# Two-step graph layer with top-p attention, neighbour diffusion and layer norm

A Trainium2 kernel in Tile, and a series of changes to it. Each change is traced through the code, then its result is given.

The kernel runs two steps over 26 row tiles of 128 nodes. In each step, generators for weights, measuring, settling, gathering, diffusing and finishing are advanced one `next` at a time by strings of letters, seven substeps to a round. Attention weights of a tile are made in four column sections through `ps_l`, kept in one of the `es` buffers, transposed through `ps_t` and summed against the node rows in `ps_a`, while `diffuse` sums neighbour rows in `ps_r`. The first step's end writes the second step's keys into `after` and its node rows into `xw`. Tracked dependencies guard every buffer, and the closing loop chains the instructions of the tensor, scalar and vector engines from the first round on, and those of GPSIMD from the second step on, in the order of the text.

## The kernel

This version passes the check below. Parts that the changes do not touch are left out, as marked.

~~~python
import math
from contextlib import ExitStack
import concourse.bass as bass
import concourse.tile as tile
from concourse import mybir
from concourse.masks import make_identity
from concourse._compat import with_exitstack
F32 = mybir.dt.float32
I32 = mybir.dt.int32
I16 = mybir.dt.int16
U8 = mybir.dt.uint8
AF = mybir.ActivationFunctionType
ALU = mybir.AluOpType
AX = mybir.AxisListType
PSUM = bass.MemoryType.PSUM
P = 128
N = 3327
D = 256
DA = 64
NT = (N + P - 1) // P
NP = NT * P
ND = D // P
TOP_P = 0.9
LN_EPS = 1e-5
SCALE = 1.9
BITS = 27
FIRST = 2.0 ** -7
# ... lines 28 to 42 left out
):
    nc = tc.nc
    const = ctx.enter_context(tc.tile_pool(name="const", bufs=1))
    nodes = ctx.enter_context(tc.tile_pool(name="nodes", bufs=1))
    epool = ctx.enter_context(tc.tile_pool(name="e", bufs=4))
    scan = ctx.enter_context(tc.tile_pool(name="scan", bufs=1))
    adjp = ctx.enter_context(tc.tile_pool(name="adjp", bufs=2))
    tpool = ctx.enter_context(tc.tile_pool(name="tpool", bufs=2))
    row = ctx.enter_context(tc.tile_pool(name="row", bufs=2))
    small = ctx.enter_context(tc.tile_pool(name="small", bufs=4))
    ps_l = ctx.enter_context(tc.tile_pool(name="ps_l", bufs=2, space=PSUM))
    ps_t = ctx.enter_context(tc.tile_pool(name="ps_t", bufs=2, space=PSUM))
    ps_a = ctx.enter_context(tc.tile_pool(name="ps_a", bufs=1, space=PSUM))
    ps_r = ctx.enter_context(tc.tile_pool(name="ps_r", bufs=1, space=PSUM))
    ps_m = ctx.enter_context(tc.tile_pool(name="ps_m", bufs=2, space=PSUM))
    x0 = nodes.tile([P, NT, D + 1], F32, tag="x0", name="x0")
    xf1 = nodes.tile([P, NT, D], F32, tag="xf1", name="xf1")
    xa1 = nodes.tile([P, NT, D + 1], F32, tag="xa1", name="xa1")
    kT = nodes.tile([DA, NP], F32, tag="kT", name="kT")
    rrs = nodes.tile([P, NT], F32, tag="rrs", name="rrs")
# ... lines 63 to 67 left out
    ident = const.tile([P, P], F32, tag="ident", name="ident")
    make_identity(nc, ident)
    w1 = const.tile([P, ND, DA], F32, tag="w1", name="w1")
    w3 = const.tile([P, ND, DA], F32, tag="w3", name="w3")
    w2 = const.tile([DA, DA], F32, tag="w2", name="w2")
# ... lines 73 to 75 left out
    u1 = const.tile([P, 2, ND, D], F32, tag="u1", name="u1")
    u2 = const.tile([P, 2, ND, D], F32, tag="u2", name="u2")
    gam = const.tile([P, D], F32, tag="gam", name="gam")
    bet = const.tile([P, D], F32, tag="bet", name="bet")
# ... lines 80 to 86 left out
    mhalf = const.tile([P, 1], F32, tag="mhalf", name="mhalf")
    nc.gpsimd.memset(mhalf, -0.5)
    def mean_rstd(rows):
        st = small.tile([P, 6], F32, tag="bn", name="st")
        mv = small.tile([P, 2], F32, tag="mv", name="mv")
        rstd = small.tile([P, 1], F32, tag="rstd", name="rstd")
# ... lines 93 to 97 left out
    def transposed(rows):
        pt = ps_t.tile([P, 4, P], F32, tag="pt", name="pt")
        for c in range(ND):
            nc.tensor.transpose(pt[:, c, :], rows[:, c * P : (c + 1) * P], ident)
        xT = row.tile([P, ND, P], F32, tag="xT", name="xT", bufs=4)
        nc.scalar.copy(xT, pt[:, :ND, :])
        return xT
    def weights(xa, t, z):
        xT = transposed(xa[:, t, :D])
        pq = ps_m.tile([P, D], F32, tag="pm", name="pq")
        for c in range(ND):
            nc.tensor.matmul(pq[:DA, :P], w1[:, c, :], xT[:, c, :], start=c == 0, stop=c == ND - 1)
        q1 = row.tile([DA, P], F32, tag="q1", name="q1")
        nc.scalar.copy(q1, pq[:DA, :P])
        pq2 = ps_m.tile([P, D], F32, tag="pm", name="pq2")
        nc.tensor.matmul(pq2[:DA, :P], w2, q1, start=True, stop=True)
        qT = row.tile([DA, P], F32, tag="qT", name="qT")
        nc.scalar.copy(qT, pq2[:DA, :P])
        e = epool.tile([P, NP], F32, tag="e", name="e")
        for j in range(0, NP, 512):
            w = min(512, NP - j)
            pl = ps_l.tile([P, 512], F32, tag="pl", name="pl")
            nc.tensor.matmul(pl[:, :w], qT, kT[:, j : j + w], start=True, stop=True)
            nc.scalar.copy(e[:, j : j + w], pl[:, :w])
        bias = small.tile([P, 1], F32, tag="bias", name="bias")
        nc.vector.tensor_reduce(bias, e[:, :N], AX.X, ALU.max, negate=True)
        nc.vector.tensor_scalar(bias, bias, math.log(SCALE), None, ALU.add)
        nc.scalar.activation(e[:, :N], e[:, :N], AF.Exp, bias=bias, accum_out=z)
        nc.gpsimd.memset(e[:, N:NP], 0.0)
        return e
    def nucleus(es, z):
        n = len(es)
        thr = small.tile([P, 2], F32, tag="thr", name="thr")
        cand = small.tile([P, 2], F32, tag="cand", name="cand")
        ncand = small.tile([P, 2], F32, tag="ncand", name="ncand")
        over = small.tile([P, 2], F32, tag="over", name="over")
        cnt = small.tile([P, 2], F32, tag="cnt", name="cnt")
        mass = small.tile([P, 2], F32, tag="mass", name="mass")
        low = small.tile([P, 2], I32, tag="low", name="low")
# ... lines 137 to 139 left out
        for k in range(BITS - 1, -1, -1):
            nc.vector.tensor_scalar(ncand, cand, -1.0, None, ALU.mult)
            for a in range(n):
                ja = scan.tile([P, NP], U8, tag="ja", name="ja")
                nc.scalar.activation(ja, es[a], AF.Relu, bias=ncand[:, a : a + 1],
                                     accum_out=over[:, a : a + 1])
                jv = scan.tile([P, NP], U8, tag="jv", name="jv")
# ... lines 147 to 154 left out
        rc = small.tile([P, 2], F32, tag="rc", name="rc")
        nc.vector.reciprocal(rc, cand)
        nc.vector.tensor_scalar(ncand, cand, -1.0, None, ALU.mult)
        lim = small.tile([P, 2], F32, tag="lim", name="lim")
        for a in range(n):
# ... lines 160 to 163 left out
            eq = scan.tile([P, NP], U8, tag="jv", name="eq")
            nc.vector.tensor_scalar(eq, e, cand[:, c], None, ALU.is_equal)
            nth = scan.tile([P, NP], I16, tag="nth", name="nth")
# ... lines 167 to 173 left out
    def attend(e, xa, dst):
        pa = ps_a.tile([P, D + 1], F32, tag="pa", name="pa")
        for j0 in range(0, NT, 4):
            w = min(4, NT - j0)
            pt = ps_t.tile([P, 4, P], F32, tag="pt", name="pt")
            for j in range(w):
                nc.tensor.transpose(pt[:, j, :], e[:, (j0 + j) * P : (j0 + j + 1) * P], ident)
            eT = tpool.tile([P, 4, P], F32, tag="eT", name="eT", bufs=3)
# ... lines 182 to 185 left out
        ra = small.tile([P, 1], F32, tag="ra", name="ra")
        nc.vector.reciprocal(ra, pa[:, D : D + 1])
        nc.scalar.mul(dst, pa[:, :D], ra)
    def diffuse(xf, t, w, dst):
        pr = ps_r.tile([P, D + 1], F32, tag="pr", name="pr")
        half = NT // 2
        for h in range(2):
            at = adjp.tile([P, half, P], F32, tag="at", name="at")
# ... lines 194 to 198 left out
        if w > D:
            rs = small.tile([P, 1], F32, tag="rs", name="rs")
# ... lines 201 to 208 left out
    def finish(t, xf2, xa2):
        parts = (
            (transposed(xf1[:, t, :]), u1, 0),
            (transposed(xa1[:, t, :D]), u2, 0),
            (transposed(xf2), u1, 1),
            (transposed(xa2), u2, 1),
        )
        pz = ps_m.tile([P, D], F32, tag="pm", name="pz")
        for i, (xT, u, n) in enumerate(parts):
            for c in range(ND):
                nc.tensor.matmul(pz, xT[:, c, :], u[:, n, c, :],
                                 start=i == 0 and c == 0, stop=i == 3 and c == ND - 1)
        y = row.tile([P, D], F32, tag="y", name="y")
        nc.vector.tensor_tensor(y, pz, x0[:, t, :D], ALU.add)
        xr = row.tile([P, D], F32, tag="xr", name="xr")
        nc.sync.dma_start(xr, x[t * P : (t + 1) * P])
        nc.gpsimd.tensor_tensor(xr, xr, bet, ALU.add)
        mean, rstd = mean_rstd(y)
        nc.vector.tensor_scalar(y, y, mean, rstd, ALU.subtract, ALU.mult)
        nc.gpsimd.tensor_tensor(y, y, gam, ALU.mult)
        nc.gpsimd.tensor_tensor(y, y, xr, ALU.add)
        h = min(P, N - t * P)
        nc.sync.dma_start(out[t * P : t * P + h], y[:h])
    groups = [tuple(range(t, min(NT, t + 2))) for t in range(0, NT, 2)]
    for step in range(2):
        xa = (x0, xa1)[step]
        xf = (x0, xf1)[step]
        for t in range(NT):
            xT = transposed(xa[:, t, :D])
            pk = ps_m.tile([P, D], F32, tag="pm", name="pk")
# ... lines 239 to 242 left out
        def start(g):
            z = small.tile([P, 2], F32, tag="z", name="z")
            return z, [weights(xa, t, z[:, i : i + 1]) for i, t in enumerate(groups[g])]
        ready = start(0)
        for g, ts in enumerate(groups):
# ... lines 248 to 251 left out
            for t in ts:
                if step == 0:
                    diffuse(xf, t, D + 1, xf1[:, t, :])
                else:
                    xf2s.append(row.tile([P, D], F32, tag="xf2", name="xf2"))
                    diffuse(xf, t, D, xf2s[-1])
            nucleus(es, z)
            for i, t in enumerate(ts):
                if step == 0:
                    attend(es[i], xa, xa1[:, t, :D])
                else:
                    xa2 = row.tile([P, D], F32, tag="xa2", name="xa2")
# ... lines 264 to 266 left out
BIG = 1.0e30
SEG = 168
NSEG = -(-NP // SEG)
ROUNDS = (5, 6)
PG = (0.72168716, 3.51308980, -3.48705157)
PK = (3.57528079, -2.54929187, 0.86603878)
OFFSET = (18.0, 14.0)
TOPK = 8 * max(ROUNDS)
LNY = 0.25 * math.log(0.72)
SQG, SQK = ((c[0], c[1] / (2 * c[0]), c[2] - c[1] ** 2 / (4 * c[0])) for c in (PG, PK))
HALF = NT // 2
PARTS = -(-NT // 4)
AHEAD = (2, 2)
COUNTED = [t for t in range(NT - 2) if t % 2 == 0]
MADE = 13
HALVES = 9
FIRST = 8 * P
CUT = 4
AD = 4
DIRECT = 4
LIST = 16
KT = DIRECT + 2
IN_ORDER = mybir.DependencyInfo(mybir.DependencyClass.NoSync, mybir.DependencyReason.DATA)
NONE = NP - 1
@with_exitstack
def guess_graph_layer(ctx, tc, x, adj, w1t, w2t, w3t, u1t, u2t, ln_g, ln_b, out, flag):
    nc = tc.nc
    const = ctx.enter_context(tc.tile_pool(name="const", bufs=1))
    nodes = ctx.enter_context(tc.tile_pool(name="nodes", bufs=1))
    scan = ctx.enter_context(tc.tile_pool(name="scan", bufs=1))
    adjp = ctx.enter_context(tc.tile_pool(name="adjp", bufs=3))
    tpool = ctx.enter_context(tc.tile_pool(name="tpool", bufs=3))
    row = ctx.enter_context(tc.tile_pool(name="row", bufs=1))
    dram = ctx.enter_context(tc.tile_pool(name="dram", bufs=1, space=bass.MemoryType.DRAM))
    small = ctx.enter_context(tc.tile_pool(name="small", bufs=4))
    ps_l = ctx.enter_context(tc.tile_pool(name="ps_l", bufs=2, space=PSUM))
    ps_t = ctx.enter_context(tc.tile_pool(name="ps_t", bufs=2, space=PSUM))
    ps_a = ctx.enter_context(tc.tile_pool(name="ps_a", bufs=1, space=PSUM))
    ps_r = ctx.enter_context(tc.tile_pool(name="ps_r", bufs=1, space=PSUM))
    V, G, S, PE = nc.vector, nc.gpsimd, nc.scalar, nc.tensor
# ... lines 307 to 309 left out
    x0 = nodes.tile([P, NT, D], F32, tag="x0", name="x0")
    xw = nodes.tile([P, NT, D], F32, tag="xw", name="xw")
    both = nodes.tile([P, 2, HALF, P], F32, tag="both", name="both")
    after = nodes.tile([P, HALF, P], F32, tag="after", name="after")
# ... lines 314 to 317 left out
    es = [nodes.tile([P, NP], F32, tag=f"e{k}", name=f"e{k}") for k in range(4)]
    es += [x0.rearrange("p t d -> p (t d)")[:, k * NP : (k + 1) * NP] for k in range(2)]
    rrs = nodes.tile([P, NT], F32, tag="rrs", name="rrs")
# ... lines 321 to 324 left out
    ident = const.tile([P, P], F32, tag="ident", name="ident")
    make_identity(nc, ident)
    wk = const.tile([P, ND, 3 * DA], F32, tag="wk", name="wk")
    w1r = w1t.rearrange("(c p) a -> p c a", p=P)
    w3r = w3t.rearrange("(c p) a -> p c a", p=P)
    for k, src in enumerate((w3r, w1r, w3r)):
        nc.scalar.dma_start(wk[:, :, k * DA : (k + 1) * DA], src)
    w2d = const.tile([P, P], F32, tag="w2d", name="w2d")
    for h in range(2):
        for c in range(2):
            nc.sync.dma_start(w2d[h * DA : (h + 1) * DA, c * DA : (c + 1) * DA], w2t)
    u1 = const.tile([P, ND, 2, D], F32, tag="u1", name="u1")
    u2 = const.tile([P, ND, 2, D], F32, tag="u2", name="u2")
    gam = const.tile([P, D], F32, tag="gam", name="gam")
    bet = const.tile([P, D], F32, tag="bet", name="bet")
    uh = es[3][:, : 4 * (2 * D + 1)].rearrange("p (n d) -> p n d", n=4)
    G.memset(uh[:, :, 2 * D :], 1.0)
    for e in (es[0], es[1], es[3]):
        G.memset(e[:, N:NP], 0.0)
    half = const.tile([P, 4], F32, tag="half", name="half")
    for k, c in enumerate((-0.5, 0.5, -1.0, -0.5)):
        G.memset(half[:, k : k + 1], c)
    law = const.tile([P, 7, NT], F32, tag="law", name="law")
    one = const.tile([P, 8], F32, tag="one", name="one")
    for k, c in enumerate((1.0, -1.0, 5.0e-4, SQG[1], SQK[1], math.log(10.0), LNY, 1.0e-12)):
        G.memset(one[:, k : k + 1], c)
    of_s = const.tile([P, 4], F32, tag="of_s", name="of_s")
    for k, c in enumerate((SQG[0], SQG[2], -SQK[0], -SQK[2])):
        G.memset(of_s[:, k : k + 1], c)
    ones = const.tile([P, 1], F32, tag="ones", name="ones")
    G.memset(ones, 1.0)
    fl = const.tile([P, 1], F32, tag="fl", name="fl")
    G.memset(fl, 0.0)
    gsum = const.tile([DA, DA + 1], F32, tag="gsum", name="gsum")
    G.memset(gsum, 0.0)
    krs = const.tile([P, 2, DA + 1], F32, tag="krs", name="krs")
    G.memset(krs[:, :, DA : DA + 1], 1.0)
    upto = const.tile([P, P], F32, tag="upto", name="upto")
# ... lines 363 to 365 left out
    place = const.tile([P, P], F32, tag="place", name="place")
    G.iota(place, pattern=[[1, P]], base=0, channel_multiplier=0, allow_small_or_imprecise_dtypes=True)
    part = const.tile([P, 1], F32, tag="part", name="part")
    G.iota(part, pattern=[[1, 1]], base=0, channel_multiplier=1, allow_small_or_imprecise_dtypes=True)
    back = const.tile([P, NT], F32, tag="back", name="back")
    G.iota(back, pattern=[[-1, NT]], base=NONE, channel_multiplier=-NT, allow_small_or_imprecise_dtypes=True)
    lists = const.tile([P, NT, LIST + 1], F32, tag="lists", name="lists")
    over = const.tile([P, NT], F32, tag="over", name="over")
    index = const.tile([P, NT, DIRECT + 1], I32, tag="index", name="index")
    ax = dram.tile([NT, P, D], F32, tag="ax", name="ax")
    bx = dram.tile([P, NT, D + 1], F32, tag="bx", name="bx")
    vx = dram.tile([P, NT, D], F32, tag="vx", name="vx")
    sx = dram.tile([NT, P, D], F32, tag="sx", name="sx")
    cx = dram.tile([NT, P, KT * P], F32, tag="cx", name="cx")
    qm = const.tile([P, 2, 2 * DA + 2], F32, tag="qm", name="qm")
    rec = const.tile([P, 2, 4, NT], F32, tag="rec", name="rec")
    bb = const.tile([P, TOPK + 1], F32, tag="bb", name="bb")
    G.memset(bb[:, 0:1], 0.0)
    w2x = const.tile([P, P], F32, tag="w2x", name="w2x")
    def spread_of(rows):
        st = small.tile([P, 6], F32, tag="bn", name="st")
        mv = small.tile([P, 2], F32, tag="mv", name="mv")
# ... lines 388 to 390 left out
    def inverse(mv):
        rstd = small.tile([P, 1], F32, tag="rstd", name="rstd")
# ... lines 393 to 395 left out
    def transposed(rows, pt=None, xT=None):
        if pt is None:
            pt = ps_t.tile([P, 4, P], F32, tag="pt", name="pt")
        for c in range(ND):
            PE.transpose(pt[:, c, :], rows[:, c * P : (c + 1) * P], ident)
        if xT is None:
            xT = tpool.tile([P, ND, P], F32, tag="xT", name="xT", bufs=2)
        S.copy(xT, pt[:, :ND, :])
        return xT
    def prep(xT, t):
        j, h = divmod(t, 2)
        pk = ps_t.tile([P, 4, P], F32, tag="pt", name="pk")
        for c in range(ND):
            PE.matmul(pk[:, 0, :], wk[:, c, h * DA : h * DA + P], xT[:, c, :], start=c == 0, stop=c == ND - 1)
        if t in COUNTED:
            for c in range(ND):
                PE.matmul(pk[:, 1, :DA], xT[:, c, :], wk[:, c, :DA], start=c == 0, stop=c == ND - 1)
        kp = (low, high)[h]
        kr = krs[:, t // 2 % 2, :]
        if t in COUNTED:
            S.copy(kr[:, :DA], pk[:, 1, :DA])
        S.copy(after[kp, j, :], pk[kp, 0, :])
        S.copy(query_of(t), pk[query_at(t), 0, :])
        if t not in COUNTED:
            return
        yield
        pg = ps_t.tile([P, 4, P], F32, tag="pt", name="pg")
        PE.matmul(pg[:DA, 0, : DA + 1], kr[:, :DA], kr, start=True, stop=True)
        gt = small.tile([DA, DA + 1], F32, tag="gt", name="gt", bufs=2)
        S.copy(gt, pg[:DA, 0, : DA + 1])
        G.tensor_tensor(gsum, gsum, gt, ALU.add)
    def moments(step, gram):
        gs = small.tile([DA, DA + 1], F32, tag="gs", name="gs", bufs=1)
        n = sum(rows_of(t) for t in COUNTED)
        V.tensor_scalar(gs, gram, 1.0 / n, None, ALU.mult)
        pq = ps_t.tile([P, 4, P], F32, tag="pt", name="pq")
        PE.matmul(pq[:, 0, : DA + 1], w2x[:DA, :], gs, start=True, stop=True)
        V.tensor_copy(qm[:, step, :DA], w2d[:, :DA])
        V.tensor_copy(qm[:, step, DA : DA + 1], pq[:, 0, DA : DA + 1])
        V.tensor_copy(qm[:, step, DA + 1 : 2 * DA + 1], pq[:, 0, :DA])
        V.tensor_scalar(qm[:, step, 2 * DA + 1 :], pq[:, 0, DA : DA + 1], -1.0, None, ALU.mult)
    def project(step, t, queries=True, law=True):
        qp = query_at(t)
        pq = ps_t.tile([P, 4, P], F32, tag="pt", name="pq")
        pm = pq[:, 1:3, :].rearrange("p a b -> p (a b)")[:, : 2 * DA + 2]
        qT = ms = None
        if queries:
            PE.matmul(pq[:, 0, :], w2d[qp, :], query_of(t), start=True, stop=True)
        if law:
            PE.matmul(pm, query_of(t), qm[qp, step, :], start=True, stop=True)
        if queries:
            qT = tpool.tile([P, P], F32, tag="qT", name="qT", bufs=3)
            S.copy(qT, pq[:, 0, :])
        if not law:
            return qT, ms
        mq = small.tile([P, 2 * DA + 2], F32, tag="mq", name="mq", bufs=2)
        S.copy(mq, pm)
        yield
        ms = small.tile([P, 9], F32, tag="ms", name="ms")
        col = lambda k: ms[:, k : k + 1]
        V.scalar_tensor_tensor(mq[:, : DA + 1], mq[:, : DA + 1], 1.0, mq[:, DA + 1 :], ALU.mult, ALU.mult,
                               accum_out=col(1))
        minus = mq[:, 2 * DA + 1 :]
        G.tensor_tensor(col(2), col(1), half[:, 1:2], ALU.pow)
        G.tensor_scalar(ms[:, 3:7], of_s, col(2), 1.0e-4, ALU.mult, ALU.add)
        G.tensor_scalar(col(7), col(1), 0.5, minus, ALU.mult, ALU.subtract)
        G.tensor_scalar(col(7), col(7), 0.25, LNY - 0.25 * math.log(0.1 / N), ALU.mult, ALU.add)
        G.tensor_scalar(col(8), col(1), minus, col(4), ALU.subtract, ALU.add)
        return qT, col
    def laws(ts):
        at = lambda k, a, b: law[:, k, a:b]
        few_of = [ts[h::2][n : n + 3] for n in range(0, len(ts), 3) for h in range(2)]
        for few in filter(len, few_of):
            pq = ps_t.tile([P, 4, P], F32, tag="pt", name="pq")
            pm = pq.rearrange("p a b -> p (a b)")[:, : 3 * (2 * DA + 2)].rearrange("p (t n) -> p t n", t=3)
            for k, t in enumerate(few):
                PE.matmul(pm[:, k, :], query_of(t), qm[query_at(t), 1, :], start=True, stop=True)
            wide = scan.tile([P, NP], F32, tag="w", name="wide")
            mq = wide[:, : 3 * (2 * DA + 2)].rearrange("p (t n) -> p t n", t=3)
            V.tensor_copy(mq[:, : len(few)], pm[:, : len(few)])
            V.tensor_copy(law[:, 2, few[0] : few[-1] + 1 : 2], mq[:, : len(few), DA])
            for k, t in enumerate(few):
                V.scalar_tensor_tensor(mq[:, k, : DA + 1], mq[:, k, : DA + 1], 1.0, mq[:, k, DA + 1 :],
                                       ALU.mult, ALU.mult, accum_out=at(1, t, t + 1))
            yield
        a, b = ts[0], ts[-1] + 1
        s, var, m = (at(k, a, b) for k in range(3))
        S.activation(s, var, AF.Ln, bias=con(7))
        S.activation(s, s, AF.Exp, scale=0.5)
        for k, c in ((3, SQG[0]), (4, SQG[2]), (5, -SQK[0]), (6, -SQK[2])):
            G.tensor_scalar(at(k, a, b), s, c, 1.0e-4, ALU.mult, ALU.add)
        G.tensor_tensor(at(4, a, b), at(4, a, b), var, ALU.add)
        G.tensor_tensor(at(4, a, b), at(4, a, b), m, ALU.add)
        G.tensor_scalar(m, m, 0.25, LNY - 0.25 * math.log(0.1 / N), ALU.mult, ALU.add)
        G.tensor_scalar(var, var, 0.125, None, ALU.mult)
        G.tensor_tensor(var, var, m, ALU.add)
    def law_of(t):
        return lambda k: law[:, {7: 1, 8: 4}.get(k, k), t : t + 1]
    def weights(step, t, live, known=True):
        r = dict(Z=rec[:, step, 3, t : t + 1])
        qT, r["ms"] = yield from project(step, t, law=known and not step)
        if known and step:
            r["ms"] = law_of(t)
        yield
        r["ms"] = r["ms"] or early.get(t)
        r["e"] = e = es[(2, 3, 0, 1, 4, 5)[t % 6] if step else t % 4]
        r["za"] = za = small.tile([P, CUT + 1], F32, tag="za", name="za")
        live[step, t] = r
        w = HALF * P
        wd = w // CUT
        for n in range(CUT):
            c = n * wd
            pl = ps_l.tile([P, 2, 512], F32, tag="pl", name="pl")
            for a in range(2):
                p = slice(a * DA, (a + 1) * DA)
                PE.matmul(pl[:, a, :wd], qT[p, :],
                          keys_of(step, a).rearrange("p a b -> p (a b)")[:, c : c + wd],
                          start=True, stop=True)
            if n < CUT - 1:
                S.activation(e.rearrange("p (a n) -> p a n", a=2)[:, :, c : c + wd], pl[:, :, :wd],
                             AF.Exp, accum_out=za[:, n : n + 1])
                yield
            else:
                S.activation(e.rearrange("p (a n) -> p a n", a=2)[:, :, c : w - 1], pl[:, :, : wd - 1],
                             AF.Exp, accum_out=za[:, n : n + 1])
                S.activation(e[:, w - 1 : w], pl[:, 0, wd - 1 : wd], AF.Exp, accum_out=za[:, n + 1 :])
# ... lines 522 to 531 left out
    def con(k):
        return one[:, k : k + 1]
    def through(e, f, guess, sign, total):
        ja = scan.tile([P, NP], U8, tag="ja", name="ja")
        S.activation(ja, e, f, bias=guess, scale=sign, accum_out=total)
    def measured_once(r):
        e, ms = r["e"], r["ms"]
        col = guessed(r, small.tile([P, 17], F32, tag="g", name="g"))
# ... lines 540 to 547 left out
        oa = small.tile([P, 3], F32, tag="oa", name="oa")
# ... lines 549 to 565 left out
    def measured_twice(r):
        e, ms = r["e"], r["ms"]
        col = guessed(r, small.tile([P, 18], F32, tag="g", name="g"))
        S.activation(col(1), col(0), AF.Exp, scale=-1.0, bias=con(5))
        S.activation(col(11), col(2), AF.Square, bias=con(4))
        G.tensor_scalar(col(11), col(11), ms(5), ms(6), ALU.mult, ALU.add)
        G.tensor_scalar(col(5), col(1), OFFSET[1], None, ALU.mult)
        yield
        oa = small.tile([P, 3], F32, tag="oa", name="oa")
# ... lines 575 to 607 left out
    def measured(step, r):
        return measured_twice(r) if step else measured_once(r)
    def settle(step, t, r):
        e, col, Z = r["e"], r["col"], r["Z"]
        n = 8 * ROUNDS[step]
        d2 = small.tile([P, 1], F32, tag="d2", name="d2")
        need = small.tile([P, 1], F32, tag="need", name="need")
        w = scan.tile([P, NP], F32, tag="w", name="w")
# ... lines 616 to 618 left out
        cand = small.tile([P, NSEG * 8], F32, tag="cand", name="cand", bufs=1)
# ... lines 620 to 633 left out
        cum = small.tile([P, TOPK], F32, tag="cum", name="cum", bufs=1)
        V.tensor_tensor_scan(cum[:, :n], bb[:, :n], bb[:, :n], 0.0, ALU.add, ALU.max)
        dr = small.tile([P, TOPK], F32, tag="dr", name="dr", bufs=1)
# ... lines 637 to 640 left out
        r["ra"] = ra = small.tile([P, 1], F32, tag="ra", name="ra")
        if t in (0, NT - 1):
            rb = small.tile([P, 1], F32, tag="rb", name="rb", bufs=1)
# ... lines 644 to 652 left out
    def prove(step):
        v8, t, tn, Z = (rec[:, step, k, :] for k in range(4))
        ok = small.tile([P, NT], F32, tag="cum", name="ok", bufs=1)
        o2 = small.tile([P, NT], F32, tag="dr", name="o2", bufs=1)
# ... lines 657 to 664 left out
        f = small.tile([P, 1], F32, tag="f", name="f")
# ... lines 666 to 674 left out
    class Sums:
        def __init__(self, step, live, xa, ahead):
            self.step, self.live, self.xa, self.ahead = step, live, xa, ahead
            self.turned, self.eT, self.out = 0, {}, {}
        def turn(self, g, made):
            while self.turned <= min(g + self.ahead, PARTS * (made + 1) - 1):
                t, k = divmod(self.turned, PARTS)
                e, j0 = self.live[self.step, t]["e"], 4 * k
                w = min(4, NT - j0)
                pt = ps_t.tile([P, 4, P], F32, tag="pt", name="pt")
                for j in range(w):
                    PE.transpose(pt[:, j, :], e[:, (j0 + j) * P : (j0 + j + 1) * P], ident)
                eT = tpool.tile([P, 4, P], F32, tag="eT", name="eT", bufs=3)
                S.copy(eT[:, :w, :], pt[:, :w, :])
                self.eT[self.turned] = eT
                self.turned += 1
        def sum(self, g):
            t, k = divmod(g, PARTS)
            if k == 0:
                self.pa = ps_a.tile([P, 2 * D], F32, tag="pa", name="pa")[:, :D]
            eT = self.eT.pop(g)
            for c in range(4 * k, min(4 * k + 4, NT)):
                j = c % HALF * 2 + c // HALF
                PE.matmul(self.pa, eT[:, c - 4 * k, :], self.xa[:, j, :], start=c == 0, stop=c == NT - 1)
            if k < PARTS - 1:
                return None
            if self.step:
                return t, (self.pa, self.live.pop((self.step, t))["ra"])
            n = rows_of(t)
            dst = row.tile([P, D], F32, tag="xa", name="xa", bufs=2)
            if n < P:
                V.memset(dst, 0.0)
            S.activation(dst[:n], self.pa[:n], AF.Copy, scale=self.live.pop((self.step, t))["ra"][:n])
            return t, dst
    def listed():
        for t in range(NT):
            fm = small.tile([P, NT], F32, tag="fm", name="fm", bufs=2)
            size = HALF if t < HALVES else AD
            for j0 in range(0, NT, size):
                n = min(size, NT - j0)
                at = (roomy[(2 * t + j0 // HALF) % 4] if t < HALVES else
                      adjp.tile([P, AD, P], F32, tag="at", name="at", bufs=2))
                nc.sync.dma_start(at[:, :n], adj[t, :, j0 : j0 + n, :])
                V.tensor_reduce(fm[:, j0 : j0 + n], at[:, :n], AX.X, ALU.max, apply_absolute_value=True)
                if j0 + n < NT:
                    yield
            V.scalar_tensor_tensor(fm, fm, 0.0, back, ALU.is_gt, ALU.mult)
            V.memset(fm[:, t : t + 1], 0.0)
            ls = lists[:, t, :]
            V.max(ls[:, :8], fm)
            V.match_replace(fm, ls[:, :8], fm, 0.0)
            V.max(ls[:, 8:LIST], fm)
            G.tensor_scalar(index[:, t, :DIRECT], ls[:, :DIRECT], -1.0, float(NONE), ALU.mult, ALU.add)
            of = small.tile([P, LIST], F32, tag="of", name="of", bufs=2)
            V.tensor_scalar(of[:, DIRECT:], ls[:, DIRECT:LIST], 0.0, None, ALU.is_gt, ALU.add,
                            accum_out=over[:, t : t + 1])
            done.append(t)
            yield
    def packed(t):
        assert t in done
        ls, ov = lists[:, t, :], over[:, t : t + 1]
        pb = ps_t.tile([P, 4, P], F32, tag="pt", name="pb")
        PE.matmul(pb[:, 0, :1], upto, ov, start=True, stop=True)
        S.copy(ls[:, LIST:], pb[:, 0, :1])
        yield
        ohs[t] = oh = small.tile([P, P], F32, tag="oh", name="oh", bufs=2)
        V.tensor_scalar(oh, place, ov, ls[:, LIST:], ALU.subtract, ALU.is_lt)
        V.scalar_tensor_tensor(oh, place, ls[:, LIST:], oh, ALU.is_ge, ALU.mult)
    def gathered(t):
        oh = ohs.pop(t)
        ls, n = lists[:, t, :], LIST - DIRECT
        po = ps_t.tile([P, 4, P], F32, tag="pt", name="po")
        PE.matmul(po[:, 0, : n + 1], oh, ls[:, DIRECT:], start=True, stop=True)
        lo = small.tile([P, n], F32, tag="lo", name="lo", bufs=2)
        S.copy(lo, po[:, 0, :n])
        nth = small.tile([P, 1], F32, tag="nth", name="nth")
        S.activation(nth, po[:, 0, n : n + 1], AF.Identity, scale=-1.0, bias=part)
        yield
        of = small.tile([P, LIST], F32, tag="of", name="of", bufs=2)
        V.scalar_tensor_tensor(of[:, :n], place[:, :n], nth, lo, ALU.is_equal, ALU.mult, accum_out=nth)
        G.tensor_scalar(index[:, t, DIRECT:], nth, -1.0, float(NONE), ALU.mult, ALU.add)
        ac = adjp.tile([P, KT, P], F32, tag="ac", name="ac", bufs=2)
# ... lines 757 to 765 left out
    def fetched(table, t, w):
        xgs[t] = xg = adjp.tile([P, KT - 1, D + 1], F32, tag="xg", name="xg", bufs=2)
# ... lines 768 to 772 left out
    def diffuse(ac, xg, own, w):
        pr = ps_r.tile([P, 2 * D], F32, tag="pr", name="pr")
        for k in range(KT):
            PE.matmul(pr[:, :w], ac[:, k, :], own if k == KT - 1 else xg[:, k, :w],
                      start=k == 0, stop=k == KT - 1)
            if k < KT - 1:
                yield
        return pr
    def first_end(t):
        aT = transposed(live.pop(("r", t)))
        yield
        pz = ps_r.tile([P, 2 * D], F32, tag="pr", name="pz")
        for c in range(ND):
            PE.matmul(pz, aT[:, c, :], u2[:, c].rearrange("p n d -> p (n d)"), start=c == 0, stop=c == ND - 1)
        S.copy(xw[:, t, :], pz[:, D:])
        sv = row.tile([P, D], F32, tag="sv", name="sv", bufs=2)
        S.copy(sv, pz[:, :D])
        G.tensor_tensor(sv, sv, x0[:, t, :], ALU.add)
        nc.sync.dma_start(sx[t], sv)
        yield
        yield from prep(aT, t)
    def finish(t, y, pa, ra):
        V.scalar_tensor_tensor(y, pa, ra, y, ALU.mult, ALU.add)
        yield
        mv = spread_of(y)
        yield
        xr = row.tile([P, D], F32, tag="xr", name="xr", bufs=1)
        nc.sync.dma_start(xr, x[t * P : (t + 1) * P])
        rstd = inverse(mv)
        nm = small.tile([P, 1], F32, tag="nm", name="nm")
        G.tensor_scalar(nm, mv[:, 0:1], rstd, -1.0, ALU.mult, ALU.mult)
        yield
        if t == NT - 1:
            G.tensor_tensor(xr, xr, bet, ALU.add)
            V.scalar_tensor_tensor(y, y, mv[:, 0:1], gam, ALU.subtract, ALU.mult)
            V.scalar_tensor_tensor(y, y, rstd, xr, ALU.mult, ALU.add)
        else:
            S.activation(y, y, AF.Identity, bias=nm, scale=rstd)
            G.tensor_tensor(y, y, gam, ALU.mult)
            G.tensor_tensor(xr, xr, bet, ALU.add)
            G.tensor_tensor(y, y, xr, ALU.add)
        h = min(P, N - t * P)
        nc.sync.dma_start(out[t * P : t * P + h], y[:h])
    def proof():
        prove(1)
        yield
        pf = ps_t.tile([P, 4, P], F32, tag="pt", name="pf")
        PE.matmul(pf[:1, 0, :1], fl, ones, start=True, stop=True)
        V.tensor_copy(flag, pf[:1, 0, :1])
    live, ohs, acs, xgs, done, early = {}, {}, {}, {}, [], {}
    none = iter(())
    def run(work, n=99):
        for _ in range(n):
            next(work, None)
    def returned(work):
        while True:
            try:
                next(work)
            except StopIteration as end:
                return end.value[1]
    hT = xw.rearrange("p t (c r) -> p t c r", r=P)
    def products():
        for t in range(NT):
            pool, tag = ((ps_r, "pr"), (ps_a, "pa"))[t % 2]
            pz = pool.tile([P, 2 * D], F32, tag=tag, name="pz")
            for c in range(ND):
                PE.matmul(pz, hT[:, t, c, :], u1[:, c].rearrange("p n d -> p (n d)"),
                          start=c == 0, stop=c == ND - 1)
            u = uh[:, t % 4, :]
            (V.tensor_copy if t < MADE and t % 2 or t >= MADE and t % 3 == 0 else S.copy)(u[:, : 2 * D], pz)
            nc.sync.dma_start(ax[t], u[:, :D])
            nc.sync.dma_start(bx[:, t, :], u[:, D:])
            yield
    wide = scan.tile([P, NP], F32, tag="w", name="wide")
    roomy = [e[:, k * HALF * P : (k + 1) * HALF * P].rearrange("p (j r) -> p j r", r=P)
             for e in (wide, es[2]) for k in range(2)]
    lister, product = listed(), products()
    begun = [weights(0, t, live, False) for t in range(3)]
    pgram = ps_a.tile([P, 2 * D], F32, tag="pa", name="pgram")
    scaled, turned, made = {}, {}, {}
    for q in range(HALF + 5):
        if 0 <= q - 3 < HALF:
            k, pk = q - 3, made.pop(q - 3)
            V.tensor_copy(both[:, :, k, :], pk[:, :2, :])
            if 2 * k in COUNTED:
                V.tensor_copy(krs[:, k % 2, :DA], pk[:, 2, :DA])
        if q < HALF:
            mv = small.tile([P, 2, 2], F32, tag="mv2", name="mv2", bufs=2)
            rn = small.tile([P, 2, 2], F32, tag="rn2", name="rn2", bufs=3)
            for h in range(2):
                st = small.tile([P, 6], F32, tag="bn", name="st")
                V.bn_stats(st, x0[:, 2 * q + h, :])
                V.bn_aggr(mv[:, h, :], st)
            G.tensor_scalar(rn[:, 0, :], mv[:, :, 1], LN_EPS, None, ALU.add)
            G.tensor_tensor(rn[:, 0, :], rn[:, 0, :], half[:, 0::3], ALU.pow)
            G.tensor_tensor(rn[:, 1, :], mv[:, :, 0], rn[:, 0, :], ALU.mult)
            G.tensor_scalar(rn[:, 1, :], rn[:, 1, :], -1.0, None, ALU.mult)
            scaled[q] = rn
        if q >= 5:
            run(lister, 1)
        if 0 <= q - 2 < HALF:
            k, pt = q - 2, turned.pop(q - 2)
            S.copy(hT[:, 2 * k : 2 * k + 2].rearrange("p t c r -> p (t c) r"), pt)
            pk = ps_t.tile([P, 4, P], F32, tag="pt", name="pk")
# ... lines 877 to 884 left out
        if 0 <= q - 1 < HALF:
            k, rn = q - 1, scaled.pop(q - 1)
            pt = ps_t.tile([P, 4, P], F32, tag="pt", name="pt")
# ... lines 888 to 906 left out
        if q == 10:
            pw = ps_t.tile([P, 4, P], F32, tag="pt", name="pw")
            PE.transpose(pw[:, 0, :], w2d, ident)
            S.copy(w2x, pw[:, 0, :])
    moments(0, pgram[:DA, : DA + 1])
    for k in range(3):
        early[k] = returned(project(0, k, queries=False))
    live[0, 0]["ms"] = early[0]
    run(begun[0])
    run(packed(0))
    for n in range(2):
        nc.sync.dma_start(u2[:, :, n], u2t[n].rearrange("(c p) e -> p c e", p=P))
    nc.sync.dma_start(gam, ln_g.to_broadcast([P, D]))
    nc.sync.dma_start(bet, ln_b.to_broadcast([P, D]))
    def spread(step, t):
        rr = rrs[:, t : t + 1]
        own = row.tile([P, D + 1], F32, tag="own", name="own", bufs=2)
        nc.sync.dma_start(*((own[:, :D], vx[:, t, :]) if step else (own, bx[:, t, :])))
        s1 = row.tile([P, D], F32, tag="s1", name="s1", bufs=4)
        nc.sync.dma_start(s1, (sx if step else ax)[t])
        a, w = acs.pop(t), D + 1 - step
        pr = yield from diffuse(a, xgs.pop(t), own[:, :w], w)
        if step == 0:
            nc.sync.dma_start(cx[t], a.rearrange("p k r -> p (k r)"))
        yield
        if step == 0:
            V.reciprocal(rr, pr[:, D : D + 1])
        V.scalar_tensor_tensor(s1, pr[:, :D], rr, s1, ALU.mult, ALU.add)
        if step == 0:
            nc.sync.dma_start(vx[:, t, :], s1)
        else:
            live["f", t] = s1
    def refetch(t):
        acs[t] = adjp.tile([P, KT, P], F32, tag="ac", name="ac", bufs=2)
        nc.sync.dma_start(acs[t].rearrange("p k r -> p (k r)"), cx[t])
        yield from fetched(vx, t, D)
    PLAN = (("mdsssa", "mcdsssa", "edawwp", "msda", "mpdea", "gdwwq", "emgq"),
            ("llcmss", "lnms", "lwwnfd", "lcmdsssggggg", "fsmwqdf", "llmdf", "lmwd"))
    LAST = {NT - 1: ("cfss", "cn", "nd", "sss", "fdddddsf", "f", ""), NT: ("c", "", "", "ff", "ff", "fv", "f"),
            NT + 1: ("fv", "f", "", "", "f", "f", "f")}
    OPEN = {-1: ("llcmss", "lnms", "lwwnfd", "lcmdsssggggg", "fmgswqdf", "llmdf", "lmwfdm"),
            0: ("cmssggg", "nms", "wwnfd", "cmdsss", "fsmgwqdf", "mdf", "mwd"),
            1: ("cmss", "nms", "wwnfd", "cmdsssggggg", "fsmwqdf", "mgdf", "mwd")}
    OPEN[2] = OPEN[3] = OPEN[1]
    fetching = itertools.chain(*(refetch(t) for t in range(NT)))
    LATE = (1, 4)
    BLOCKS = ({}, {1: (0, 1), 2: ()})
    trace, begin = nc.cur_bb.bb.instructions, len(nc.cur_bb.bb.instructions)
    work = dict(m=none, d=none, f=none)
    later = {}
    ordered = []
    for step in range(2):
        sums = Sums(step, live, xw if step else x0, AHEAD[step])
        for i in range(-1, NT + 2):
            if step == 0 and i == NT - 3:
                begun = [weights(1, t, live, False) for t in range(3)]
            if step == 1 and i == -1:
                ordered.append(len(trace))
            if step == 1 and i == -1:
                run(begun[0])
                prove(0)
                for e in es[4:]:
                    G.memset(e[:, N:NP], 0.0)
            work.update(
                n=work["m"],
                c=work["d"],
                d=settle(step, i, live[step, i]) if valid(i) else none,
                m=measured(step, live[step, i + 1]) if valid(i + 1) else none,
                s=spread(step, i - 2 + 2 * step) if valid(i - 2 + 2 * step) else none,
                w=later.pop((step, i + 2), none),
                e=first_end(i - 2) if step == 0 and valid(i - 2) else none,
                a=itertools.islice(lister, 9 if i else 3) if step == 0 else none,
                p=packed(i + 1) if step == 0 and i >= 0 and valid(i + 1) else none,
                g=fetching if step else gathered(i) if valid(i) else none,
                b=none, q=none, v=proof() if step and i == NT else work.get("v", none),
                l=laws(range(3, NT)) if step and i == -1 else work["l"] if step and i == 0 else none,
            )
            if i >= 0 and valid(i + 3):
                later[step, i + 3] = weights(step, i + 3, live)
                work["q"] = itertools.islice(later[step, i + 3], 2 - step)
            if step == 0 and i >= NT - 2 and i < NT + 1:
                work["w"] = itertools.islice(begun[i - NT + 2], CUT - 1)
            if step == 0 and i >= NT - 3 and i < NT:
                work["q"] = itertools.islice(begun[i - NT + 3], 1)
            if i == -1:
                work["w"] = begun[1] if step == 0 else itertools.chain(begun[1], begun[2])
            if step == 0 and i == 0:
                work["w"] = begun[2]
            if step == 0 and i < 1:
                work["b"] = itertools.islice(product, MADE if i else NT)
            for k in range(PARTS):
                g = PARTS * (i - 1) + k - LATE[step]
                summing = valid(g // PARTS)
                if step and valid((g + AHEAD[1]) // PARTS):
                    sums.turn(g + (k == 2), min(i, NT - 1))
                for c in "bb" + ({**OPEN, **LAST}.get(i, PLAN[1]) if step else PLAN[0])[k]:
                    next(work[c], None)
                if summing and not step:
                    sums.turn(g, min(i, NT - 1))
                for n in BLOCKS[step].get(k, (0,)) if summing else ():
                    ended = sums.sum(g + n)
                    if ended and step == 0:
                        live["r", ended[0]] = ended[1]
                    elif ended:
                        work["f"] = finish(ended[0], live.pop(("f", ended[0])), *ended[1])
            if step == 1 and i == -1:
                run(work["m"])
            if step == 0 and i == -1:
                G.memset(es[2][:, N:NP], 0.0)
            if step and i < 1:
                next(fetching)
            for c in ("lcnwqsepb" if i > -1 else "cnwqsepb") if step else "cmwqsepgb":
                run(work[c])
            if step == 0 and i == NT:
                moments(1, gsum)
                for t in range(3):
                    live[1, t]["ms"] = returned(project(1, t, queries=False))
    run(work["f"])
    for engine, since in ((PE.engine, begin), (S.engine, begin), (V.engine, begin), (G.engine, ordered[0])):
        queue = [i for i in trace[since:] if i.engine == engine]
        for one_, next_ in zip(queue, queue[1:]):
            tc.add_manual_dep(next_, one_.name, IN_ORDER, reason="order of the text")
@with_exitstack
def tile_graph_layer(ctx, tc, *args):
    keep = ctx.enter_context(tc.tile_pool(name="keep", bufs=1))
    flag = keep.tile([1, 1], I32, tag="flag", name="flag")
# ... lines 1033 to 1036 left out
def kernel(x, adj, L0_gnn_W1, L0_gnn_W2, L0_gnn_W3, L0_gnn_U1, L0_gnn_U2, L0_gnn_ln_g, L0_gnn_ln_b):
# ... lines 1038 to 1057 left out
    for name, a in given.items():
        a = np.ascontiguousarray(a)
        arrays[f"in_{name}"] = a
        args.append(nc.dram_tensor(f"in_{name}", a.shape, mybir.dt.from_np(a.dtype), kind="ExternalInput").ap())
    args.append(nc.dram_tensor("out_0", (N, D), F32, kind="ExternalOutput").ap())
# ... lines 1063 to 1067 left out
~~~

## The check

Each version is built for the chip and then run in the instruction-level simulator with its race detector on. The run must end, and the outputs must be finite and agree with the reference within bounds. A version can fail by a data race (a PSUM bank conflict among them), a semaphore race, a deadlock, NaN or inf, wrong values, a read of memory that it has not written, or a refusal by the build. The simulator fills memory that was never written with NaN and refuses most reads of bytes that still belong to an earlier tile. Tile gives a tile its slot at its first write; tiles of one tag take their slots in the order in which the code first writes them, while other ready work may be reordered; a deadlock over slots is found when the kernel is built.

## Change 1, to the kernel above

~~~diff
--- before.py
+++ after.py
@@ -692,6 +692,10 @@
             t, k = divmod(g, PARTS)
             if k == 0:
                 self.pa = ps_a.tile([P, 2 * D], F32, tag="pa", name="pa")[:, :D]
+                if not self.step:
+                    self.dst = row.tile([P, D], F32, tag="xa", name="xa", bufs=2)
+                    if rows_of(t) < P:
+                        V.memset(self.dst, 0.0)
             eT = self.eT.pop(g)
             for c in range(4 * k, min(4 * k + 4, NT)):
                 j = c % HALF * 2 + c // HALF
@@ -700,10 +704,7 @@
                 return None
             if self.step:
                 return t, (self.pa, self.live.pop((self.step, t))["ra"])
-            n = rows_of(t)
-            dst = row.tile([P, D], F32, tag="xa", name="xa", bufs=2)
-            if n < P:
-                V.memset(dst, 0.0)
+            n, dst = rows_of(t), self.dst
             S.activation(dst[:n], self.pa[:n], AF.Copy, scale=self.live.pop((self.step, t))["ra"][:n])
             return t, dst
     def listed():
@@ -781,16 +782,21 @@
     def first_end(t):
         aT = transposed(live.pop(("r", t)))
         yield
+        if t == NT - 1:
+            yield from prep(aT, t)
+            yield
         pz = ps_r.tile([P, 2 * D], F32, tag="pr", name="pz")
         for c in range(ND):
             PE.matmul(pz, aT[:, c, :], u2[:, c].rearrange("p n d -> p (n d)"), start=c == 0, stop=c == ND - 1)
-        S.copy(xw[:, t, :], pz[:, D:])
+        copy = V.tensor_copy if t == NT - 1 else S.copy
+        copy(xw[:, t, :], pz[:, D:])
         sv = row.tile([P, D], F32, tag="sv", name="sv", bufs=2)
-        S.copy(sv, pz[:, :D])
+        copy(sv, pz[:, :D])
         G.tensor_tensor(sv, sv, x0[:, t, :], ALU.add)
         nc.sync.dma_start(sx[t], sv)
-        yield
-        yield from prep(aT, t)
+        if t < NT - 1:
+            yield
+            yield from prep(aT, t)
     def finish(t, y, pa, ra):
         V.scalar_tensor_tensor(y, pa, ra, y, ALU.mult, ALU.add)
         yield
@@ -918,6 +924,13 @@
         nc.sync.dma_start(u2[:, :, n], u2t[n].rearrange("(c p) e -> p c e", p=P))
     nc.sync.dma_start(gam, ln_g.to_broadcast([P, D]))
     nc.sync.dma_start(bet, ln_b.to_broadcast([P, D]))
+    def foreseen():
+        moments(1, gsum)
+        for t in range(3):
+            yield
+            early[t] = returned(project(1, t, queries=False))
+            if (1, t) in live:
+                live[1, t]["ms"] = early[t]
     def spread(step, t):
         rr = rrs[:, t : t + 1]
         own = row.tile([P, D + 1], F32, tag="own", name="own", bufs=2)
@@ -944,7 +957,10 @@
             ("llcmss", "lnms", "lwwnfd", "lcmdsssggggg", "fsmwqdf", "llmdf", "lmwd"))
     LAST = {NT - 1: ("cfss", "cn", "nd", "sss", "fdddddsf", "f", ""), NT: ("c", "", "", "ff", "ff", "fv", "f"),
             NT + 1: ("fv", "f", "", "", "f", "f", "f")}
-    OPEN = {-1: ("llcmss", "lnms", "lwwnfd", "lcmdsssggggg", "fmgswqdf", "llmdf", "lmwfdm"),
+    END = {NT - 1: ("mdsss", "mcdsss", "edwwp", "msd", "mpde", "gdwwq", "emgql"),
+           NT: ("l", "cl", "el", "", "e", "", "e"),
+           NT + 1: ("", "ee", "ssw", "ess", "sssss", "ssss", "")}
+    OPEN = {-1: ("llcmss", "lnms", "lnfd", "lcmdsssggggg", "fmgsqdf", "llmwdf", "lmwfdm"),
             0: ("cmssggg", "nms", "wwnfd", "cmdsss", "fsmgwqdf", "mdf", "mwd"),
             1: ("cmss", "nms", "wwnfd", "cmdsssggggg", "fsmwqdf", "mgdf", "mwd")}
     OPEN[2] = OPEN[3] = OPEN[1]
@@ -972,24 +988,30 @@
                 c=work["d"],
                 d=settle(step, i, live[step, i]) if valid(i) else none,
                 m=measured(step, live[step, i + 1]) if valid(i + 1) else none,
-                s=spread(step, i - 2 + 2 * step) if valid(i - 2 + 2 * step) else none,
+                s=(itertools.chain(spread(0, NT - 2), spread(0, NT - 1)) if step == 0 and i == NT + 1 else
+                   spread(step, i - 2 + 2 * step) if valid(i - 2 + 2 * step) and (step or i < NT) else none),
                 w=later.pop((step, i + 2), none),
                 e=first_end(i - 2) if step == 0 and valid(i - 2) else none,
                 a=itertools.islice(lister, 9 if i else 3) if step == 0 else none,
                 p=packed(i + 1) if step == 0 and i >= 0 and valid(i + 1) else none,
                 g=fetching if step else gathered(i) if valid(i) else none,
                 b=none, q=none, v=proof() if step and i == NT else work.get("v", none),
-                l=laws(range(3, NT)) if step and i == -1 else work["l"] if step and i == 0 else none,
+                l=laws(range(3, NT)) if step and i == -1 else work["l"] if step and i == 0 else
+                  foreseen() if step == 0 and i == NT - 1 else work.get("l", none) if not step else none,
             )
             if i >= 0 and valid(i + 3):
                 later[step, i + 3] = weights(step, i + 3, live)
                 work["q"] = itertools.islice(later[step, i + 3], 2 - step)
-            if step == 0 and i >= NT - 2 and i < NT + 1:
+            if step == 0 and i == NT + 1:
+                work["w"] = begun[0]
+            if step == 1 and i == 0:
+                work["w"] = begun[2]
+            if step == 0 and i >= NT - 2 and i < NT:
                 work["w"] = itertools.islice(begun[i - NT + 2], CUT - 1)
             if step == 0 and i >= NT - 3 and i < NT:
                 work["q"] = itertools.islice(begun[i - NT + 3], 1)
             if i == -1:
-                work["w"] = begun[1] if step == 0 else itertools.chain(begun[1], begun[2])
+                work["w"] = begun[1]
             if step == 0 and i == 0:
                 work["w"] = begun[2]
             if step == 0 and i < 1:
@@ -999,7 +1021,7 @@
                 summing = valid(g // PARTS)
                 if step and valid((g + AHEAD[1]) // PARTS):
                     sums.turn(g + (k == 2), min(i, NT - 1))
-                for c in "bb" + ({**OPEN, **LAST}.get(i, PLAN[1]) if step else PLAN[0])[k]:
+                for c in "bb" + ({**OPEN, **LAST}.get(i, PLAN[1]) if step else END.get(i, PLAN[0]))[k]:
                     next(work[c], None)
                 if summing and not step:
                     sums.turn(g, min(i, NT - 1))
@@ -1017,10 +1039,6 @@
                 next(fetching)
             for c in ("lcnwqsepb" if i > -1 else "cnwqsepb") if step else "cmwqsepgb":
                 run(work[c])
-            if step == 0 and i == NT:
-                moments(1, gsum)
-                for t in range(3):
-                    live[1, t]["ms"] = returned(project(1, t, queries=False))
     run(work["f"])
     for engine, since in ((PE.engine, begin), (S.engine, begin), (V.engine, begin), (G.engine, ordered[0])):
         queue = [i for i in trace[since:] if i.engine == engine]
~~~

The change regroups the end of the first step: `first_end(NT - 1)` runs `prep` first, the last two `spread` calls both run in round `NT + 1`, and `foreseen` computes the second step's moments early. Two things are to be checked: whether `pz` and the `pr` of `diffuse` can take turns in the single `ps_r` slot, and whether `gsum` is complete when `foreseen` reads it.

Round `NT + 1` is i = 27 and follows `("", "ee", "ssw", "ess", "sssss", "ssss", "")`. The two `e` at k = 1 transpose tile 25 and run `prep`, which returns without a yield because 25 is not in `COUNTED`. At k = 2 two `s` start `spread(0, NT - 2)`: `diffuse` issues 2 of its `KT` = 6 matmuls into `pr`, one per `next`. At k = 3 the `e` stands before the next `s`, so the matmuls into `pz` fall between the second and third matmul of `pr`.

`ps_r` has `bufs=1`. `pz` waits for the slot of `pr`. `pr` gives it up only after its 4 remaining matmuls and the two vector instructions that read it. The closing loop chains the `PE.engine` instructions of the rounds with `IN_ORDER`, so those 4 matmuls wait for `pz`. The circle is closed, and later loads starve behind it.

`gsum` gets its last addition from tile 22, whose `first_end` is run out in round 24. `foreseen` first reads it at k = 6 of round 25, so that place holds.

Verdict: it deadlocks.

Result: the version deadlocked.

~~~text
DeadlockException: Deadlock detected!
Tile xr_9466 (needed by I-9467, InstDMACopy from kernel.py::806) is waiting for a slot of tag 'xr' (without tag= or offset=, a tile's tag is its name) of pool 'row' (bufs=1); all of that tag's slots are held by xr_9230.
Tile ac_8623 (needed by I-8624, InstDMACopy from kernel.py::954) is waiting for a slot of tag 'ac' (without tag= or offset=, a tile's tag is its name) of pool 'adjp' (bufs=2); all of that tag's slots are held by ac_8080, ac_8304.
Tile own_8719 (needed by I-8720, InstDMACopy from kernel.py::937) is waiting for a slot of tag 'own' (without tag= or offset=, a tile's tag is its name) of pool 'row' (bufs=2); all of that tag's slots are held by own_8493, own_8521.
[cut]
~~~

## Change 2, to the kernel above

~~~diff
--- before.py
+++ after.py
@@ -692,6 +692,10 @@
             t, k = divmod(g, PARTS)
             if k == 0:
                 self.pa = ps_a.tile([P, 2 * D], F32, tag="pa", name="pa")[:, :D]
+                if not self.step:
+                    self.dst = row.tile([P, D], F32, tag="xa", name="xa", bufs=2)
+                    if rows_of(t) < P:
+                        V.memset(self.dst, 0.0)
             eT = self.eT.pop(g)
             for c in range(4 * k, min(4 * k + 4, NT)):
                 j = c % HALF * 2 + c // HALF
@@ -700,10 +704,7 @@
                 return None
             if self.step:
                 return t, (self.pa, self.live.pop((self.step, t))["ra"])
-            n = rows_of(t)
-            dst = row.tile([P, D], F32, tag="xa", name="xa", bufs=2)
-            if n < P:
-                V.memset(dst, 0.0)
+            n, dst = rows_of(t), self.dst
             S.activation(dst[:n], self.pa[:n], AF.Copy, scale=self.live.pop((self.step, t))["ra"][:n])
             return t, dst
     def listed():
@@ -781,16 +782,22 @@
     def first_end(t):
         aT = transposed(live.pop(("r", t)))
         yield
-        pz = ps_r.tile([P, 2 * D], F32, tag="pr", name="pz")
+        if t == NT - 1:
+            yield from prep(aT, t)
+            yield
+        pool, tag = (ps_a, "pa") if t == NT - 1 else (ps_r, "pr")
+        pz = pool.tile([P, 2 * D], F32, tag=tag, name="pz")
         for c in range(ND):
             PE.matmul(pz, aT[:, c, :], u2[:, c].rearrange("p n d -> p (n d)"), start=c == 0, stop=c == ND - 1)
-        S.copy(xw[:, t, :], pz[:, D:])
+        copy = V.tensor_copy if t == NT - 1 else S.copy
+        copy(xw[:, t, :], pz[:, D:])
         sv = row.tile([P, D], F32, tag="sv", name="sv", bufs=2)
-        S.copy(sv, pz[:, :D])
+        copy(sv, pz[:, :D])
         G.tensor_tensor(sv, sv, x0[:, t, :], ALU.add)
         nc.sync.dma_start(sx[t], sv)
-        yield
-        yield from prep(aT, t)
+        if t < NT - 1:
+            yield
+            yield from prep(aT, t)
     def finish(t, y, pa, ra):
         V.scalar_tensor_tensor(y, pa, ra, y, ALU.mult, ALU.add)
         yield
@@ -918,6 +925,13 @@
         nc.sync.dma_start(u2[:, :, n], u2t[n].rearrange("(c p) e -> p c e", p=P))
     nc.sync.dma_start(gam, ln_g.to_broadcast([P, D]))
     nc.sync.dma_start(bet, ln_b.to_broadcast([P, D]))
+    def foreseen():
+        moments(1, gsum)
+        for t in range(3):
+            yield
+            early[t] = returned(project(1, t, queries=False))
+            if (1, t) in live:
+                live[1, t]["ms"] = early[t]
     def spread(step, t):
         rr = rrs[:, t : t + 1]
         own = row.tile([P, D + 1], F32, tag="own", name="own", bufs=2)
@@ -944,7 +958,10 @@
             ("llcmss", "lnms", "lwwnfd", "lcmdsssggggg", "fsmwqdf", "llmdf", "lmwd"))
     LAST = {NT - 1: ("cfss", "cn", "nd", "sss", "fdddddsf", "f", ""), NT: ("c", "", "", "ff", "ff", "fv", "f"),
             NT + 1: ("fv", "f", "", "", "f", "f", "f")}
-    OPEN = {-1: ("llcmss", "lnms", "lwwnfd", "lcmdsssggggg", "fmgswqdf", "llmdf", "lmwfdm"),
+    END = {NT - 1: ("mdsss", "mcdsss", "edwwp", "msd", "mpde", "gdwwq", "emgql"),
+           NT: ("l", "cl", "el", "", "e", "", "e"),
+           NT + 1: ("", "ee", "ssw", "ess", "sssss", "ssss", "")}
+    OPEN = {-1: ("llcmss", "lnms", "lnfd", "lcmdsssggggg", "fmgsqdf", "llmdf", "lmwfdm"),
             0: ("cmssggg", "nms", "wwnfd", "cmdsss", "fsmgwqdf", "mdf", "mwd"),
             1: ("cmss", "nms", "wwnfd", "cmdsssggggg", "fsmwqdf", "mgdf", "mwd")}
     OPEN[2] = OPEN[3] = OPEN[1]
@@ -972,24 +989,30 @@
                 c=work["d"],
                 d=settle(step, i, live[step, i]) if valid(i) else none,
                 m=measured(step, live[step, i + 1]) if valid(i + 1) else none,
-                s=spread(step, i - 2 + 2 * step) if valid(i - 2 + 2 * step) else none,
+                s=(itertools.chain(spread(0, NT - 2), spread(0, NT - 1)) if step == 0 and i == NT + 1 else
+                   spread(step, i - 2 + 2 * step) if valid(i - 2 + 2 * step) and (step or i < NT) else none),
                 w=later.pop((step, i + 2), none),
                 e=first_end(i - 2) if step == 0 and valid(i - 2) else none,
                 a=itertools.islice(lister, 9 if i else 3) if step == 0 else none,
                 p=packed(i + 1) if step == 0 and i >= 0 and valid(i + 1) else none,
                 g=fetching if step else gathered(i) if valid(i) else none,
                 b=none, q=none, v=proof() if step and i == NT else work.get("v", none),
-                l=laws(range(3, NT)) if step and i == -1 else work["l"] if step and i == 0 else none,
+                l=laws(range(3, NT)) if step and i == -1 else work["l"] if step and i == 0 else
+                  foreseen() if step == 0 and i == NT - 1 else work.get("l", none) if not step else none,
             )
             if i >= 0 and valid(i + 3):
                 later[step, i + 3] = weights(step, i + 3, live)
                 work["q"] = itertools.islice(later[step, i + 3], 2 - step)
-            if step == 0 and i >= NT - 2 and i < NT + 1:
+            if step == 0 and i == NT + 1:
+                work["w"] = begun[0]
+            if step == 1 and i == 0:
+                work["w"] = begun[2]
+            if step == 0 and i >= NT - 2 and i < NT:
                 work["w"] = itertools.islice(begun[i - NT + 2], CUT - 1)
             if step == 0 and i >= NT - 3 and i < NT:
                 work["q"] = itertools.islice(begun[i - NT + 3], 1)
             if i == -1:
-                work["w"] = begun[1] if step == 0 else itertools.chain(begun[1], begun[2])
+                work["w"] = begun[1]
             if step == 0 and i == 0:
                 work["w"] = begun[2]
             if step == 0 and i < 1:
@@ -999,7 +1022,7 @@
                 summing = valid(g // PARTS)
                 if step and valid((g + AHEAD[1]) // PARTS):
                     sums.turn(g + (k == 2), min(i, NT - 1))
-                for c in "bb" + ({**OPEN, **LAST}.get(i, PLAN[1]) if step else PLAN[0])[k]:
+                for c in "bb" + ({**OPEN, **LAST}.get(i, PLAN[1]) if step else END.get(i, PLAN[0]))[k]:
                     next(work[c], None)
                 if summing and not step:
                     sums.turn(g, min(i, NT - 1))
@@ -1017,10 +1040,6 @@
                 next(fetching)
             for c in ("lcnwqsepb" if i > -1 else "cnwqsepb") if step else "cmwqsepgb":
                 run(work[c])
-            if step == 0 and i == NT:
-                moments(1, gsum)
-                for t in range(3):
-                    live[1, t]["ms"] = returned(project(1, t, queries=False))
     run(work["f"])
     for engine, since in ((PE.engine, begin), (S.engine, begin), (V.engine, begin), (G.engine, ordered[0])):
         queue = [i for i in trace[since:] if i.engine == engine]
~~~

The change regroups the end of the first step, with the last `first_end` taking its `pz` from `ps_a`, both late `spread` calls in round `NT + 1`, and moments computed by `foreseen`. Two things are to be checked: whether the `pa` slot is free while `pz` needs it, and whether `prep` writes the last keys into `after` before `begun[0]` reads them.

`ps_a` has one `pa` slot. Tile 25 takes it for parts 175 to 181, and `S.activation(dst[:n], self.pa[:n], ...)` reads it out at k = 0 of round 27. The third `e` of that round, at k = 3, fills `pz`, and both `copy` calls empty it in the same `next`. The next `pa` is written in the second step when 7 * (i - 1) + k - 4 = 0, at i = 1, k = 4. Every access that frees the slot precedes the next owner in the text, so the chained queues can move. `diffuse`, begun at k = 2, has `ps_r` to itself.

`begun[0]` has had one `next` in round 23 and three in round 24, which issue sections 0 to 2. Section 3 reads columns 1248 to 1663 of `after`, up to block 12, the block of tiles 24 and 25. `prep` of tile 24 is the `e` at k = 6 of round 26. `prep` of tile 25 is the second `e` at k = 1 of round 27. The `w` of `"ssw"` comes at k = 2, so the matmuls follow both copies and wait for them.

Verdict: it passes the check.

Result: the version passed the check.

## Change 3, on top of change 2

~~~diff
--- before.py
+++ after.py
@@ -782,22 +782,16 @@
     def first_end(t):
         aT = transposed(live.pop(("r", t)))
         yield
-        if t == NT - 1:
-            yield from prep(aT, t)
-            yield
-        pool, tag = (ps_a, "pa") if t == NT - 1 else (ps_r, "pr")
-        pz = pool.tile([P, 2 * D], F32, tag=tag, name="pz")
+        pz = ps_r.tile([P, 2 * D], F32, tag="pr", name="pz")
         for c in range(ND):
             PE.matmul(pz, aT[:, c, :], u2[:, c].rearrange("p n d -> p (n d)"), start=c == 0, stop=c == ND - 1)
-        copy = V.tensor_copy if t == NT - 1 else S.copy
-        copy(xw[:, t, :], pz[:, D:])
+        S.copy(xw[:, t, :], pz[:, D:])
         sv = row.tile([P, D], F32, tag="sv", name="sv", bufs=2)
-        copy(sv, pz[:, :D])
+        S.copy(sv, pz[:, :D])
         G.tensor_tensor(sv, sv, x0[:, t, :], ALU.add)
         nc.sync.dma_start(sx[t], sv)
-        if t < NT - 1:
-            yield
-            yield from prep(aT, t)
+        yield
+        yield from prep(aT, t)
     def finish(t, y, pa, ra):
         V.scalar_tensor_tensor(y, pa, ra, y, ALU.mult, ALU.add)
         yield
~~~

The change gives `first_end` one order for every tile again: `pz` from `ps_r`, copies on the scalar engine, then `prep`. Two things are to be checked: whether `pz` is read out before `diffuse` needs the one `pr` slot in round `NT + 1`, and whether `prep` of tile `NT - 1` writes `after` before the last section of `begun[0]` reads it.

In round `NT + 1` the plan gives `"ee"` at k = 1. The first `e` transposes tile 25; the second fills `pz`, and both `S.copy` read it out before the yield. `diffuse` writes `pr` for the first time with the first `s` of `"ssw"` at k = 2. The one `ps_r` slot therefore passes from `pz` to `pr` with no access of `pz` outstanding in the text, and this place holds.

`prep` of tile 25 now stands behind a second yield and takes the third `e`, in `"ess"` at k = 3. The `w` at k = 2 is `begun[0]`, which has had one `next` in round 23 and three in round 24, so it issues section 3: columns 1248 to 1663 of `after`. Tile 25 has j = 12 and h = 1, and its keys fill columns 1536 to 1663 of the second half.

The matmul for a = 1 reads partitions 64 to 127 across all 416 columns. The last 128 have no writer yet, and a copy later in the text cannot hold the read back. The read meets unwritten bytes of `after`.

Verdict: it reads memory that it has not written, or goes out of bounds.

Result: the version read memory that it had not written, or went out of bounds.

~~~text
RuntimeError: Attempt to read data for sbuf tensor after_98 (id: 10) accessed memory that's partially uninitialized
~~~

## Change 4, on top of change 2

~~~diff
--- before.py
+++ after.py
@@ -1003,11 +1003,7 @@
             if i >= 0 and valid(i + 3):
                 later[step, i + 3] = weights(step, i + 3, live)
                 work["q"] = itertools.islice(later[step, i + 3], 2 - step)
-            if step == 0 and i == NT + 1:
-                work["w"] = begun[0]
-            if step == 1 and i == 0:
-                work["w"] = begun[2]
-            if step == 0 and i >= NT - 2 and i < NT:
+            if step == 0 and i >= NT - 2 and i < NT + 1:
                 work["w"] = itertools.islice(begun[i - NT + 2], CUT - 1)
             if step == 0 and i >= NT - 3 and i < NT:
                 work["q"] = itertools.islice(begun[i - NT + 3], 1)
~~~

The change drops the assignments of `begun[0]` in round `NT + 1` and `begun[2]` in round 0 of the second step, and extends the sliced runs to round `NT`. Two things are to be checked: whether `begun[2]` issues its last section before `measured_twice` uses tile 2, and whether `es[0]` has no first-step reader left when `begun[2]` writes it.

`weights` called with `known` false yields after `project` and after each of sections 0 to 2, so section 3 needs a fifth `next`. `begun[2]` gets one as `q` in round 25 and three from `run(work["w"])` in round 26. In the second step, round -1 names `begun[1]`, and round 0 takes `later.pop((step, i + 2), none)`; `later` holds only tiles from 3 on there, so this is `none`. Nothing advances `begun[2]` a fifth time.

Its `za` has `CUT + 1` = 5 columns. Sections 0 to 2 write columns 0 to 2; columns 3 and 4 belong to the missing section. Round 1 hands this `r` to `measured`, and the row total needs all five. `small` rotates 4 slots, so those two columns still hold an earlier tile's `za`, and the read is refused. On a chip the stale sums would give wrong weights.

The last first-step user of `es[0]` is tile 24. Its transposes and its `settle` are all issued by the end of round 25, before `begun[2]` writes there in round 26, so that place holds.

Verdict: it reads memory that it has not written, or goes out of bounds.

Result: the version read memory that it had not written, or went out of bounds.

~~~text
RuntimeError: Attempt to read data for sbuf tensor za_8480 (id: 1145) accessed memory that's potentially conflicting with
  - za_7379 (line 502, id: 1007)
~~~

## Change 5, on top of change 2

~~~diff
--- before.py
+++ after.py
@@ -704,7 +704,10 @@
                 return None
             if self.step:
                 return t, (self.pa, self.live.pop((self.step, t))["ra"])
-            n, dst = rows_of(t), self.dst
+            n = rows_of(t)
+            dst = row.tile([P, D], F32, tag="xa", name="xa", bufs=2)
+            if n < P:
+                V.memset(dst, 0.0)
             S.activation(dst[:n], self.pa[:n], AF.Copy, scale=self.live.pop((self.step, t))["ra"][:n])
             return t, dst
     def listed():
~~~

The change makes `sum` create and, for the short tile, clear a fresh `dst` at its last part, while the earlier creation of `self.dst` stays. Two things are to be checked: whether the unused `self.dst` tiles leave the two `xa` slots available to each `dst`, and whether the rows of the last `dst` beyond `n` are zero when `transposed` reads them.

A tile takes its slot at its first write. `self.dst` is still created at part 0 of every tile, but only `V.memset(self.dst, 0.0)` ever writes one, and only for tile 25; the other 25 take no slot. Each `dst` is first written at k = 0 of round t + 2 and last read by the transposes of `first_end` in that same round. Round 26 needs most: `dst` of tile 24 from k = 0, and the cleared `self.dst` of tile 25 at k = 1, where g = 175. `bufs=2` covers both. That `self.dst` has no access after its memset, and tile 24 is transposed at k = 2, so both slots can be free before round 27 writes the last `dst`.

Tile 25 has n = 3327 - 3200 = 127 rows. `V.memset(dst, 0.0)` clears all 128 partitions of the fresh tile, and `S.activation(dst[:n], ...)` overlaps it and so follows it on partitions 0 to 126. `sum` returns this `dst`, and `transposed` reads its 128 partitions: 127 rows of sums and one row of zeros.

Verdict: it passes the check.

Result: the version passed the check.

## Change 6, on top of change 2

~~~diff
--- before.py
+++ after.py
@@ -961,7 +961,7 @@
     END = {NT - 1: ("mdsss", "mcdsss", "edwwp", "msd", "mpde", "gdwwq", "emgql"),
            NT: ("l", "cl", "el", "", "e", "", "e"),
            NT + 1: ("", "ee", "ssw", "ess", "sssss", "ssss", "")}
-    OPEN = {-1: ("llcmss", "lnms", "lnfd", "lcmdsssggggg", "fmgsqdf", "llmdf", "lmwfdm"),
+    OPEN = {-1: ("llcmss", "lnms", "lnfd", "lcmdsssggggg", "fmgsqdf", "llmwdf", "lmwfdm"),
             0: ("cmssggg", "nms", "wwnfd", "cmdsss", "fsmgwqdf", "mdf", "mwd"),
             1: ("cmss", "nms", "wwnfd", "cmdsssggggg", "fsmwqdf", "mgdf", "mwd")}
     OPEN[2] = OPEN[3] = OPEN[1]
@@ -1012,7 +1012,7 @@
             if step == 0 and i >= NT - 3 and i < NT:
                 work["q"] = itertools.islice(begun[i - NT + 3], 1)
             if i == -1:
-                work["w"] = begun[1]
+                work["w"] = begun[1] if step == 0 else itertools.chain(begun[1], begun[2])
             if step == 0 and i == 0:
                 work["w"] = begun[2]
             if step == 0 and i < 1:
~~~

The change chains `begun[2]` behind `begun[1]` in the second step's opening round and adds one `w` to that round's plan. Two things are to be checked: whether `es[0]` has no first-step reader left when `begun[2]` writes it there, and whether each section of `begun[2]` is issued exactly once, with `live[1, 2]["ms"]` from the second step, though round 0 names it again.

First-step tiles with t % 4 = 0 use `es[0]`; the last is tile 24. At k = 6 of round 25, g = 173, and `turn` runs on to 175, so parts 168 to 174 of tile 24 are all transposed. Its `settle` is run out as `c` in that round. `begun[2]` picks `es[0]` through `(2, 3, 0, 1, 4, 5)[t % 6]` and writes it only in round -1 of the second step. Its `Exp` activations follow all those reads in the text and wait for them.

`begun[2]` had one `next` in round 25, which ran `project`. In round -1 the chain first finishes `begun[1]`, then enters `begun[2]`, and `run(work["w"])` drains it, so its four sections are issued there. Round 0 assigns an exhausted generator, and `next(work[c], None)` issues nothing. `project` with `law` false returns no `ms`, so the second `next` takes `early.get(t)`. `foreseen` stored `early[2]` from `project(1, t, queries=False)` on its fourth `next`, at k = 2 of round 26, so `live[1, 2]["ms"]` is the second step's.

Verdict: it passes the check.

Result: the version passed the check.
